# A change to a kernel

A Trainium2 kernel in Tile. Each change is traced through the code before it is run; then its result is given, and at the end why.

## The inputs

From the reference program:

~~~python
kernel_name = 'mk_cond_seq_d2_seqx_r2_79ede9'
~~~

The reference program's inputs, by name, type and shape:

~~~text
x: float32 [64, 128, 512]
cond_2048: float32 [64, 1024]
mask_BxSx1_fk1: float32 [64, 128, 1]
mask_BxS_ff1: float32 [64, 128]
L0_cond_ln_w: float32 [512]
L0_cond_ln_b: float32 [512]
L0_cond_Wq: float32 [512, 512]
L0_cond_bq: float32 [512]
L0_cond_Wk: float32 [512, 512]
L0_cond_bk: float32 [512]
L0_cond_Wv: float32 [512, 512]
L0_cond_bv: float32 [512]
L0_cond_W_emb: float32 [1024, 1024]
L0_cond_b_emb: float32 [1024]
L0_cond_ln2_w: float32 [512]
L0_cond_ln2_b: float32 [512]
L0_cond_W_out: float32 [512, 512]
L0_cond_b_out: float32 [512]
L1_cond_norm_w: float32 [512]
L1_cond_norm_b: float32 [512]
L1_cond_q_w: float32 [512, 512]
L1_cond_q_b: float32 [512]
L1_cond_k_w: float32 [512, 512]
L1_cond_k_b: float32 [512]
L1_cond_v_w: float32 [512, 512]
L1_cond_v_b: float32 [512]
L1_cond_emb_w: float32 [1024, 1024]
L1_cond_emb_b: float32 [1024]
L1_cond_sb_norm_w: float32 [512]
L1_cond_sb_norm_b: float32 [512]
L1_cond_out_w: float32 [512, 512]
L1_cond_out_b: float32 [512]
~~~

## The kernel

This version passes the check below.

~~~python
from contextlib import ExitStack
import concourse.bass as bass
import concourse.tile as tile
from concourse import mybir
from concourse.masks import make_identity
from concourse._compat import with_exitstack
FP = mybir.dt.float32
AF = mybir.ActivationFunctionType
ALU = mybir.AluOpType
AX = mybir.AxisListType
PSUM = bass.MemoryType.PSUM
P = 128
G = 4
EPS = 1e-5
NEG = 1.0e6
_COLS = [
    ("L0_cond_ln_w", 4),
    ("L0_cond_ln_b", 4),
    ("L0_cond_bk", 4),
    ("L0_cond_ln2_w", 4),
    ("L0_cond_ln2_b", 4),
    ("L0_cond_b_emb", 8),
    ("L1_cond_norm_w", 4),
    ("L1_cond_norm_b", 4),
    ("L1_cond_q_b", 4),
    ("L1_cond_k_b", 4),
    ("L1_cond_sb_norm_w", 4),
    ("L1_cond_sb_norm_b", 4),
    ("L1_cond_emb_b", 8),
]
_ROWS = ["L0_cond_bq", "L0_cond_bv", "L0_cond_b_out", "L1_cond_v_b", "L1_cond_out_b"]
_MATS = [
    "L0_cond_Wk",
    "L0_cond_Wq",
    "L0_cond_Wv",
    "L0_cond_W_out",
    "L1_cond_q_w",
    "L1_cond_k_w",
    "L1_cond_v_w",
    "L1_cond_out_w",
]
@with_exitstack
def cond_blocks(ctx: ExitStack, tc: tile.TileContext, a: dict, out: bass.AP):
    nc = tc.nc
    x = a["x"]
    B, S, D = x.shape
    NC = D // P
    H0, D0 = 8, 64
    H1, D1 = 16, 32
    TE = a["cond_2048"].shape[1]
    NT = TE // P
    NG = B // G
    T = G * S
    const = ctx.enter_context(tc.tile_pool(name="const", bufs=1))
    wpool = ctx.enter_context(tc.tile_pool(name="weights", bufs=1))
    ps = ctx.enter_context(tc.tile_pool(name="ps", bufs=4, space=PSUM))
    ps2 = ctx.enter_context(tc.tile_pool(name="ps2", bufs=2, space=PSUM))
    xp = ctx.enter_context(tc.tile_pool(name="xp", bufs=8))
    def load_x(g):
        tiles = []
        for b in range(G):
            xt = xp.tile([P, D], FP, tag="x", name=f"x_{g}_{b}")
            nc.sync.dma_start(xt, x[g * G + b])
            tiles.append(xt)
        return tiles
    def mm_tile(name):
        return ps.tile([P, 512], FP, tag="mm", name=name)
    ident = const.tile([P, P], FP, name="ident")
    make_identity(nc, ident)
    mhalf = const.tile([P, 1], FP, name="mhalf")
    nc.gpsimd.memset(mhalf, -0.5)
    cond = {0: [None, None], 1: [None, None]}
    for layer in (0, 1):
        for i in range(2):
            cond[layer][i] = const.tile([P, NC, B], FP, name=f"cond{layer}{i}")
    mask0T = const.tile([P, B], FP, name="mask0T")
    mask1T = const.tile([P, B], FP, name="mask1T")
    ncols = sum(n for _, n in _COLS)
    cols = const.tile([P, ncols], FP, name="cols")
    col_at, at = {}, 0
    for name, n in _COLS:
        col_at[name] = at
        at += n
    def col(name, c):
        return cols[:, col_at[name] + c : col_at[name] + c + 1]
    def cols_of(name):
        return cols[:, col_at[name] : col_at[name] + NC]
    x_of = {0: load_x(0)}
    w = {}
    for name in _MATS:
        w[name] = wpool.tile([P, NC, D], FP, name=name)
    rows = {}
    for name in _ROWS:
        rows[name] = const.tile([P, D], FP, name=f"row_{name}")
    with tc.tile_pool(name="setup", bufs=1) as sp, tc.tile_pool(name="wemb", bufs=4) as wep:
        vrow = sp.tile([ncols, P], FP, name="vrow")
        for name, n in _COLS:
            nc.scalar.dma_start(
                vrow[col_at[name] : col_at[name] + n, :],
                a[name].rearrange("(c p) -> c p", p=P),
            )
        ce = sp.tile([B, TE], FP, name="ce")
        nc.scalar.dma_start(ce, a["cond_2048"])
        m0 = sp.tile([B, S], FP, name="m0")
        nc.scalar.dma_start(m0, a["mask_BxSx1_fk1"].rearrange("b s o -> b (s o)"))
        m1 = sp.tile([B, S], FP, name="m1")
        nc.scalar.dma_start(m1, a["mask_BxS_ff1"])
        for name in _MATS[:3]:
            nc.sync.dma_start(w[name], a[name].rearrange("(c p) f -> p c f", p=P))
        for name in _ROWS[:3]:
            nc.sync.dma_start(rows[name], a[name].partition_broadcast(P))
        wemb = {}
        for layer, name in ((0, "L0_cond_W_emb"), (1, "L1_cond_emb_w")):
            for kc in range(NT):
                wt = wep.tile([P, 2 * D], FP, tag="wemb", name=f"wemb_{layer}_{kc}")
                nc.scalar.dma_start(wt, a[name][kc * P : (kc + 1) * P, :])
                wemb[layer, kc] = wt
            if layer == 0:
                for name in _MATS[3:]:
                    nc.sync.dma_start(w[name], a[name].rearrange("(c p) f -> p c f", p=P))
                for name in _ROWS[3:]:
                    nc.sync.dma_start(rows[name], a[name].partition_broadcast(P))
        pt = mm_tile("ps_cols")
        nc.tensor.transpose(pt[:, :ncols], vrow, ident[:ncols, :ncols])
        nc.vector.tensor_copy(cols, pt[:, :ncols])
        pt = mm_tile("ps_masks")
        nc.tensor.transpose(pt[:, :B], m0, ident[:B, :B])
        nc.tensor.transpose(pt[:, B : 2 * B], m1, ident[:B, :B])
        nc.vector.tensor_copy(mask0T, pt[:, :B])
        nc.vector.tensor_copy(mask1T, pt[:, B : 2 * B])
        th = sp.tile([B, TE], FP, name="th")
        nc.scalar.activation(th, ce, AF.Tanh, scale=0.5)
        nc.gpsimd.tensor_scalar_mul(ce, ce, 0.5)
        nc.vector.scalar_tensor_tensor(th, th, 1.0, ce, ALU.add, ALU.mult)
        seT = sp.tile([P, NT, B], FP, name="seT")
        pt = mm_tile("ps_seT")
        for kc in range(NT):
            nc.tensor.transpose(
                pt[:, kc * B : (kc + 1) * B], th[:, kc * P : (kc + 1) * P], ident[:B, :B]
            )
        nc.vector.tensor_copy(seT.rearrange("p k b -> p (k b)"), pt[:, : NT * B])
        for layer, lw, lb, be in (
            (0, "L0_cond_ln2_w", "L0_cond_ln2_b", "L0_cond_b_emb"),
            (1, "L1_cond_sb_norm_w", "L1_cond_sb_norm_b", "L1_cond_emb_b"),
        ):
            pe = ps2.tile([P, 2, 512], FP, tag="s", name=f"ps_e{layer}")
            for kc in range(NT):
                for h in range(2):
                    nc.tensor.matmul(
                        pe[:B, h, :],
                        lhsT=seT[:, kc, :],
                        rhs=wemb[layer, kc][:, h * D : (h + 1) * D],
                        start=(kc == 0),
                        stop=(kc == NT - 1),
                    )
            eo = sp.tile([B, 2 * D], FP, tag="eo", name=f"eo{layer}")
            nc.scalar.copy(eo, pe[:B].rearrange("p h f -> p (h f)"))
            pt = mm_tile(f"ps_eT{layer}")
            for c in range(2 * NC):
                nc.tensor.transpose(
                    pt[:, c * B : (c + 1) * B], eo[:, c * P : (c + 1) * P], ident[:B, :B]
                )
            ca, cb = cond[layer]
            for c in range(NC):
                s1 = sp.tile([P, B], FP, tag="s1", name=f"s1_{layer}_{c}")
                s2 = sp.tile([P, B], FP, tag="s2", name=f"s2_{layer}_{c}")
                nc.vector.tensor_scalar(
                    s1, pt[:, c * B : (c + 1) * B], col(be, c), 1.0, ALU.add, ALU.add
                )
                nc.vector.tensor_scalar(
                    s2, pt[:, (NC + c) * B : (NC + c + 1) * B], col(be, NC + c), None, ALU.add
                )
                nc.vector.tensor_scalar(ca[:, c, :], s1, col(lw, c), 0.5, ALU.mult, ALU.mult)
                nc.vector.scalar_tensor_tensor(s2, s1, col(lb, c), s2, ALU.mult, ALU.add)
                nc.vector.tensor_scalar_mul(cb[:, c, :], s2, 0.5)
    p1 = ctx.enter_context(tc.tile_pool(name="p1", bufs=1))
    p2 = ctx.enter_context(tc.tile_pool(name="p2", bufs=2))
    sm = ctx.enter_context(tc.tile_pool(name="sm", bufs=4))
    NBD = 2
    abds = []
    for i in range(NBD):
        t = const.tile([P, NC, P], FP, name=f"abd{i}")
        nc.vector.memset(t, 0.0)
        abds.append(t)
    NV1 = 2
    v1s = []
    for i in range(NV1):
        t = const.tile([P, H1, D1 + 1], FP, name=f"v1_{i}")
        nc.vector.memset(t, 1.0)
        v1s.append(t)
    def normalized(dst, src, name):
        st = sm.tile([P, 6], FP, tag="st", name=f"st_{name}")
        nc.vector.bn_stats(st, src)
        mv = sm.tile([P, 2], FP, tag="mv", name=f"mv_{name}")
        nc.vector.bn_aggr(mv, st)
        r = sm.tile([P, 2], FP, tag="r", name=f"r_{name}")
        nc.gpsimd.tensor_scalar(r[:, 0:1], mv[:, 0:1], -1.0, 0.0, ALU.mult, ALU.add)
        nc.gpsimd.tensor_scalar(mv[:, 1:2], mv[:, 1:2], EPS, 1.0, ALU.add, ALU.mult)
        nc.gpsimd.tensor_tensor(r[:, 1:2], mv[:, 1:2], mhalf, ALU.pow)
        nc.gpsimd.tensor_scalar(dst, src, r[:, 0:1], r[:, 1:2], ALU.add, ALU.mult)
        return dst
    def to_features(src, name):
        pt = mm_tile(f"pt_{name}")
        for c in range(NC):
            cs = slice(c * P, (c + 1) * P)
            nc.tensor.transpose(pt[:, cs], src[:, cs], ident)
        return pt.rearrange("p (c t) -> p c t", c=NC)
    def by_chunk(ap):
        return ap.unsqueeze(2).to_broadcast([P, NC, P])
    def project_tokens(xT, wt, b, name):
        po = mm_tile(name)
        for c in range(NC):
            nc.tensor.matmul(
                po,
                lhsT=xT[:, c, b * P : (b + 1) * P],
                rhs=wt[:, c, :],
                start=(c == 0),
                stop=(c == NC - 1),
            )
        return po
    def project_features(xT, wt, m, name):
        po = mm_tile(name)
        for c in range(NC):
            nc.tensor.matmul(
                po,
                lhsT=wt[:, c, m * P : (m + 1) * P],
                rhs=xT[:, c, :],
                start=(c == 0),
                stop=(c == NC - 1),
            )
        return po
    def mask_bias(ap, g, tag):
        mk = (p1 if tag == "mk0" else p2).tile([P, T], FP, tag=tag, name=f"{tag}_{g}")
        nc.sync.dma_start(mk, ap[g * T : (g + 1) * T].partition_broadcast(P))
        nc.gpsimd.tensor_scalar(mk, mk, -1.0, NEG, ALU.add, ALU.mult)
        return mk
    def block_input(xT, x_b, b, name, lw, lb):
        xh = p2.tile([P, D], FP, tag="xh", name=f"xh{name}")
        pt = to_features(normalized(xh, x_b, f"x{name}"), f"x{name}")
        dst = xT[:, :, b * P : (b + 1) * P]
        nc.vector.tensor_tensor(dst, pt, by_chunk(cols_of(lw)), ALU.mult)
        nc.gpsimd.tensor_tensor(dst, dst, by_chunk(cols_of(lb)), ALU.add)
    def block_output(y, x_b, gb, layer, name, wt, brow):
        nc.gpsimd.tensor_tensor(x_b, x_b, rows[brow], ALU.add)
        pt = to_features(normalized(y, y, f"y{name}"), f"y{name}")
        ca, cb = cond[layer]
        gT = p2.tile([P, NC, P], FP, tag="gT", name=f"gT{name}")
        nc.vector.tensor_tensor(gT, pt, by_chunk(ca[:, :, gb]), ALU.mult)
        nc.gpsimd.tensor_tensor(gT, gT, by_chunk(cb[:, :, gb]), ALU.add)
        t = p2.tile([P, NC, P], FP, tag="tanh", name=f"tanh{name}")
        nc.scalar.activation(t, gT, AF.Tanh)
        nc.vector.scalar_tensor_tensor(gT, t, 1.0, gT, ALU.add, ALU.mult)
        po = project_tokens(gT, wt, 0, f"po{name}")
        nc.vector.tensor_tensor(x_b, po, x_b, ALU.add)
    def block0(xs, g):
        mk = mask_bias(a["mask_BxSx1_fk1"].rearrange("b s o -> (b s o)"), g, "mk0")
        xT = p1.tile([P, NC, T], FP, tag="xT0", name=f"xT0_{g}")
        for b in range(G):
            block_input(xT, xs[b], b, f"0_{g}_{b}", "L0_cond_ln_w", "L0_cond_ln_b")
        kT = p1.tile([P, NC, T], FP, tag="kT0", name=f"kT0_{g}")
        ksum = sm.tile([P, NC, G], FP, tag="ksum", name=f"ksum_{g}", bufs=2)
        for m in range(NC):
            pk = project_features(xT, w["L0_cond_Wk"], m, f"pk0_{g}_{m}")
            nc.vector.scalar_tensor_tensor(
                kT[:, m, :], pk, col("L0_cond_bk", m), mk, ALU.add, ALU.add
            )
            k3 = kT[:, m, :].rearrange("p (b t) -> p b t", b=G)
            mx = sm.tile([P, G], FP, tag="kmx", name=f"kmx_{g}_{m}")
            nc.vector.tensor_reduce(mx, k3, AX.X, ALU.max)
            nc.gpsimd.tensor_tensor(
                k3, k3, mx.unsqueeze(2).to_broadcast([P, G, P]), ALU.subtract
            )
            nc.scalar.activation(kT[:, m, :], kT[:, m, :], AF.Exp)
            nc.vector.tensor_reduce(ksum[:, m, :], k3, AX.X, ALU.add)
        nc.vector.reciprocal(ksum, ksum)
        yield
        for b in range(G):
            n = f"{g}_{b}"
            tok = slice(b * P, (b + 1) * P)
            pq = project_tokens(xT, w["L0_cond_Wq"], b, f"pq0_{n}")
            eq = p2.tile([P, D], FP, tag="eq", name=f"eq_{n}")
            nc.vector.tensor_tensor(eq, pq, rows["L0_cond_bq"], ALU.add)
            q3 = eq.rearrange("p (h d) -> p h d", h=H0)
            mx = sm.tile([P, H0], FP, tag="qmx", name=f"qmx_{n}")
            nc.vector.tensor_reduce(mx, q3, AX.X, ALU.max)
            nc.gpsimd.tensor_tensor(
                q3, q3, mx.unsqueeze(2).to_broadcast([P, H0, D0]), ALU.subtract
            )
            nc.scalar.activation(eq, eq, AF.Exp)
            rq = sm.tile([P, H0], FP, tag="rq", name=f"rq_{n}")
            nc.vector.tensor_reduce(rq, q3, AX.X, ALU.add)
            nc.vector.reciprocal(rq, rq)
            pv = project_tokens(xT, w["L0_cond_Wv"], b, f"pv0_{n}")
            v0 = p2.tile([P, D], FP, tag="v0", name=f"v0_{n}")
            nc.vector.tensor_tensor(v0, pv, rows["L0_cond_bv"], ALU.add)
            nc.scalar.activation(
                v0, v0, AF.Copy, scale=mask0T[:, g * G + b : g * G + b + 1]
            )
            ek = p2.tile([P, D], FP, tag="ek", name=f"ek_{n}")
            pt = mm_tile(f"ptk_{n}")
            for c in range(NC):
                nc.tensor.transpose(pt[:, c * P : (c + 1) * P], kT[:, c, tok], ident)
            nc.scalar.copy(ek, pt)
            eqT = p2.tile([P, D], FP, tag="eqT", name=f"eqT_{n}")
            pt = mm_tile(f"ptq_{n}")
            for c in range(NC):
                nc.tensor.transpose(
                    pt[:, c * P : (c + 1) * P], eq[:, c * P : (c + 1) * P], ident
                )
            nc.scalar.copy(eqT, pt)
            pa = mm_tile(f"pa_{n}")
            for c in range(NC):
                cs = slice(c * P, (c + 1) * P)
                nc.tensor.matmul(pa[:, cs], lhsT=ek[:, cs], rhs=v0[:, cs], start=True, stop=True)
            abd = abds[(g * G + b) % NBD]
            pa3 = pa.rearrange("p (c l) -> p c l", c=NC)
            for j in range(2):
                r = slice(j * D0, (j + 1) * D0)
                nc.vector.tensor_tensor(
                    abd[r, :, r],
                    pa3[r, :, r],
                    ksum[r, :, b : b + 1].to_broadcast([D0, NC, D0]),
                    ALU.mult,
                )
            py = mm_tile(f"py0_{n}")
            for c in range(NC):
                cs = slice(c * P, (c + 1) * P)
                nc.tensor.matmul(py[:, cs], lhsT=eqT[:, cs], rhs=abd[:, c, :], start=True, stop=True)
            y = p2.tile([P, D], FP, tag="y", bufs=3, name=f"y0_{n}")
            nc.vector.tensor_tensor(
                y.rearrange("p (h d) -> p h d", h=H0),
                py.rearrange("p (h d) -> p h d", h=H0),
                rq.unsqueeze(2).to_broadcast([P, H0, D0]),
                ALU.mult,
            )
            block_output(y, xs[b], g * G + b, 0, f"0_{n}", w["L0_cond_W_out"], "L0_cond_b_out")
            yield
    def block1(xs, g):
        mk = mask_bias(a["mask_BxS_ff1"].rearrange("b s -> (b s)"), g, "mk1")
        xT = p1.tile([P, NC, T], FP, tag="xT1", name=f"xT1_{g}")
        for b in range(G):
            block_input(xT, xs[b], b, f"1_{g}_{b}", "L1_cond_norm_w", "L1_cond_norm_b")
        qT = p1.tile([P, NC, T], FP, tag="qT1", name=f"qT1_{g}")
        kT = p1.tile([P, NC, T], FP, tag="kT1", name=f"kT1_{g}")
        for m in range(NC):
            for dst, wn, bn in ((qT, "L1_cond_q_w", "L1_cond_q_b"), (kT, "L1_cond_k_w", "L1_cond_k_b")):
                pj = project_features(xT, w[wn], m, f"pj_{wn}_{g}_{m}")
                nc.scalar.activation(dst[:, m, :], pj, AF.Identity, bias=col(bn, m))
        yield
        for b in range(G):
            n = f"{g}_{b}"
            tok = slice(b * P, (b + 1) * P)
            pv = project_tokens(xT, w["L1_cond_v_w"], b, f"pv1_{n}")
            v1 = v1s[(g * G + b) % NV1]
            vv = v1[:, :, 0:D1]
            nc.vector.tensor_tensor(
                vv,
                pv.rearrange("p (h l) -> p h l", h=H1),
                rows["L1_cond_v_b"].rearrange("p (h l) -> p h l", h=H1),
                ALU.add,
            )
            nc.scalar.activation(vv, vv, AF.Copy, scale=mask1T[:, g * G + b : g * G + b + 1])
            y = p2.tile([P, D], FP, tag="y", bufs=3, name=f"y1_{n}")
            y4 = y.rearrange("p (s r l) -> p r s l", r=4, l=D1)
            for j in range(2):
                pS = ps2.tile([P, 2, 512], FP, tag="s", name=f"pS_{n}_{j}")
                for s in range(NC):
                    for i in range(2):
                        r = slice((2 * j + i) * D1, (2 * j + i + 1) * D1)
                        nc.tensor.matmul(
                            pS[:, i, s * P : (s + 1) * P],
                            lhsT=qT[r, s, tok],
                            rhs=kT[r, s, tok],
                            start=True,
                            stop=True,
                        )
                ss = p2.tile([P, 8, P], FP, tag="ss", bufs=3, name=f"ss_{n}_{j}")
                nc.vector.tensor_tensor(
                    ss,
                    pS.rearrange("p i (s m) -> p (i s) m", m=P),
                    mk[:, tok].unsqueeze(1).to_broadcast([P, 8, P]),
                    ALU.add,
                )
                mx = sm.tile([P, 8], FP, tag="smx", name=f"smx_{n}_{j}")
                nc.vector.tensor_reduce(mx, ss, AX.X, ALU.max)
                nc.gpsimd.tensor_tensor(
                    ss, ss, mx.unsqueeze(2).to_broadcast([P, 8, P]), ALU.subtract
                )
                nc.scalar.activation(ss, ss, AF.Exp)
                pT = p2.tile([P, 8, P], FP, tag="pT", name=f"pT_{n}_{j}")
                for i in range(2):
                    pt = mm_tile(f"ptp_{n}_{j}_{i}")
                    for s in range(NC):
                        nc.tensor.transpose(pt[:, s * P : (s + 1) * P], ss[:, 4 * i + s, :], ident)
                    dst = pT[:, 4 * i : 4 * i + 4, :].rearrange("p s m -> p (s m)")
                    if i == 0:
                        nc.scalar.copy(dst, pt)
                    else:
                        nc.vector.tensor_copy(dst, pt)
                py = mm_tile(f"py1_{n}_{j}")
                py3 = py[:, : 8 * (D1 + 1)].rearrange("p (k l) -> p k l", k=8)
                for i in range(2):
                    for s in range(NC):
                        nc.tensor.matmul(
                            py3[:, 4 * i + s, :],
                            lhsT=pT[:, 4 * i + s, :],
                            rhs=v1[:, 4 * s + 2 * j + i, :],
                            start=True,
                            stop=True,
                        )
                rs = sm.tile([P, 8], FP, tag="rs", name=f"rs_{n}_{j}")
                nc.vector.reciprocal(rs, py3[:, :, D1 : D1 + 1].rearrange("p k o -> p (k o)"))
                nc.vector.tensor_tensor(
                    y4[:, 2 * j : 2 * j + 2, :, :],
                    py3[:, :, 0:D1].rearrange("p (i s) l -> p i s l", i=2),
                    rs.rearrange("p (i s) -> p i s", i=2).unsqueeze(3).to_broadcast([P, 2, NC, D1]),
                    ALU.mult,
                )
            block_output(y, xs[b], g * G + b, 1, f"1_{n}", w["L1_cond_out_w"], "L1_cond_out_b")
            nc.sync.dma_start(out[g * G + b], xs[b])
            yield
    for _ in block0(x_of[0], 0):
        pass
    for g in range(NG):
        steps = [block1(x_of.pop(g), g)]
        if g + 1 < NG:
            x_of[g + 1] = load_x(g + 1)
            steps.insert(0, block0(x_of[g + 1], g + 1))
        for _ in zip(*steps):
            pass
_INS = (
    ["x", "cond_2048", "mask_BxSx1_fk1", "mask_BxS_ff1", "L0_cond_W_emb", "L1_cond_emb_w"]
    + _MATS
    + _ROWS
    + [name for name, _ in _COLS]
)
_OUTS = [((64, 128, 512), "float32")]
def kernel(**inputs):
    import numpy as _np
    import concourse.bacc as _bacc
    import concourse.tile as _tile
    from concourse import mybir as _mybir
    from concourse.bass_utils import run_bass_kernel_spmd as _run
    nc = _bacc.Bacc("TRN2", target_bir_lowering=False, num_devices=1)
    arrays, args = {}, {}
    for name in _INS:
        v = _np.ascontiguousarray(inputs[name])
        arrays[f"in_{name}_dram"] = v
        args[name] = nc.dram_tensor(
            f"in_{name}_dram", v.shape, _mybir.dt.from_np(v.dtype), kind="ExternalInput"
        ).ap()
    outs = [
        nc.dram_tensor(f"out_{i}_dram", shape, _mybir.dt.from_np(_np.dtype(dtype)), kind="ExternalOutput").ap()
        for i, (shape, dtype) in enumerate(_OUTS)
    ]
    with _tile.TileContext(nc) as tc:
        cond_blocks(tc, args, *outs)
    r = _run(nc, [arrays], core_ids=[0])
    return r.results[0]["out_0_dram"]
~~~

## The check

Each version is built for the chip and then run in the instruction-level simulator with its race detector on. The run must end, and the outputs must be finite and agree with the reference within bounds. A version can fail by a data race, a semaphore race, a deadlock, NaN or inf, wrong values, a read of memory that it has not written, or a refusal by the build. The simulator fills memory that was never written with NaN and refuses most reads of bytes that still belong to an earlier tile. Tile gives a tile its slot at its first write; tiles of one tag take their slots in the order in which the code first writes them, while other ready work may be reordered; a deadlock over slots is found when the kernel is built.

## Change 1, to the kernel above

~~~diff
--- before.py
+++ after.py
@@ -64,7 +64,7 @@
             tiles.append(xt)
         return tiles
     def mm_tile(name):
-        return ps.tile([P, 512], FP, tag="mm", name=name)
+        return ps.tile([P, 512], FP, tag="m"+("1" if any(t in name for t in ("py1","pj_","pv1","ptp","po1","pt_y1","pt_x1")) else "0"), bufs=2, name=name)
     ident = const.tile([P, P], FP, name="ident")
     make_identity(nc, ident)
     mhalf = const.tile([P, 1], FP, name="mhalf")
@@ -235,7 +235,7 @@
         nc.gpsimd.tensor_scalar(mk, mk, -1.0, NEG, ALU.add, ALU.mult)
         return mk
     def block_input(xT, x_b, b, name, lw, lb):
-        xh = p2.tile([P, D], FP, tag="xh", name=f"xh{name}")
+        xh = p2.tile([P, D], FP, tag="xh"+name[0], name=f"xh{name}", bufs=2)
         pt = to_features(normalized(xh, x_b, f"x{name}"), f"x{name}")
         dst = xT[:, :, b * P : (b + 1) * P]
         nc.vector.tensor_tensor(dst, pt, by_chunk(cols_of(lw)), ALU.mult)
@@ -244,10 +244,10 @@
         nc.gpsimd.tensor_tensor(x_b, x_b, rows[brow], ALU.add)
         pt = to_features(normalized(y, y, f"y{name}"), f"y{name}")
         ca, cb = cond[layer]
-        gT = p2.tile([P, NC, P], FP, tag="gT", name=f"gT{name}")
+        gT = p2.tile([P, NC, P], FP, tag="gT"+name[0], bufs=2, name=f"gT{name}")
         nc.vector.tensor_tensor(gT, pt, by_chunk(ca[:, :, gb]), ALU.mult)
         nc.gpsimd.tensor_tensor(gT, gT, by_chunk(cb[:, :, gb]), ALU.add)
-        t = p2.tile([P, NC, P], FP, tag="tanh", name=f"tanh{name}")
+        t = p2.tile([P, NC, P], FP, tag="tanh"+name[0], bufs=1, name=f"tanh{name}")
         nc.scalar.activation(t, gT, AF.Tanh)
         nc.vector.scalar_tensor_tensor(gT, t, 1.0, gT, ALU.add, ALU.mult)
         po = project_tokens(gT, wt, 0, f"po{name}")
@@ -326,7 +326,7 @@
             for c in range(NC):
                 cs = slice(c * P, (c + 1) * P)
                 nc.tensor.matmul(py[:, cs], lhsT=eqT[:, cs], rhs=abd[:, c, :], start=True, stop=True)
-            y = p2.tile([P, D], FP, tag="y", bufs=3, name=f"y0_{n}")
+            y = p2.tile([P, D], FP, tag="y0", bufs=2, name=f"y0_{n}")
             nc.vector.tensor_tensor(
                 y.rearrange("p (h d) -> p h d", h=H0),
                 py.rearrange("p (h d) -> p h d", h=H0),
@@ -360,7 +360,7 @@
                 ALU.add,
             )
             nc.scalar.activation(vv, vv, AF.Copy, scale=mask1T[:, g * G + b : g * G + b + 1])
-            y = p2.tile([P, D], FP, tag="y", bufs=3, name=f"y1_{n}")
+            y = p2.tile([P, D], FP, tag="y1", bufs=2, name=f"y1_{n}")
             y4 = y.rearrange("p (s r l) -> p r s l", r=4, l=D1)
             for j in range(2):
                 pS = ps2.tile([P, 2, 512], FP, tag="s", name=f"pS_{n}_{j}")
~~~

### Trace

1. The diff, hunk by hunk.
 - `mm_tile`: the single PSUM tag "mm" (4 bufs) becomes "m0" or "m1", chosen by substring of the name, 2 bufs each.
 - `block_input`: tag "xh" (2 bufs) becomes `"xh"+name[0]`, 2 bufs.
 - `block_output`: "gT" becomes `"gT"+name[0]`, 2 bufs; "tanh" becomes `"tanh"+name[0]`, 1 buf.
 - `block0`: y goes from "y" (3 bufs) to "y0" (2 bufs).
 - `block1`: y goes from "y" to "y1" (2 bufs).

2. PSUM banks. `[P, 512]` fp32 is 2048 bytes, one bank. m0 takes 2 and m1 takes 2. Pool ps2 tag "s" is `[P, 2, 512]`, two banks times 2 bufs, so 4. The total is 8 of 8, as before.

3. Could the name test send one group to an unexpected tag? Setup names (ps_cols, ps_masks, ps_seT, ps_eT0) hold none of the substrings, so m0. `pj_L1_cond_q_w_0_0` is m1. `to_features` makes "pt_x1_0_0" m1 and "pt_x0_0_0" m0. `po1_0_0` is m1, `po0_0_0` m0. ptk, ptq, pa, pq0, pv0, py0 and pk0 are m0. Either tag gives a correct full-bank tile, so no shape depends on the choice.

4. Can two slots of m0 or m1 deadlock? In block0 trip b=0: pq is read by the eq add, pv by the v0 add, ptk and ptq by `nc.scalar.copy`, pa by the two abd multiplies, py by the y multiply. Each reader needs SBUF tiles already written, never a later m0 tile. In block1: pv1 is drained by the `vv` add; ptp i=0 and i=1 are copied into pT; py1 is read by the reciprocal and the y4 multiply, needing only pT and v1. A tag with a single slot at a time would suffice for these chains.

5. Accumulation bits: the groups over c in `project_tokens` each own a bank. The column groups in pa, py and py3 each start and stop in one matmul, so a later clear of bits harms no partial sum.

6. SBUF tags: name[0] is "0" or "1" for both helpers (`f"0_{g}_{b}"`, `f"1_{n}"`). Does tanh with 1 buf block? t is written by the activation and last read by the following `scalar_tensor_tensor`; b=1 writes after b=0's read. That read needs gT, already held. y0/y1 with 2 slots: y is last read by its transposes in `to_features`, so y of b=2 waits only for b=0. No cycle.

7. Space. The tags are now separate, so the late-phase SBUF total is added in bytes per partition.
 const: ident 512, mhalf 32 (padded), cond 4×1024 = 4096, masks 512, cols 60×4 = 240 padded to 256, rows 5×2048 = 10240, abd 2×2048 = 4096, v1 2×16×33×4 = 4224. Sum 23968.
 weights: 8×4×512×4 = 65536.
 xp: 8×2048 = 16384.
 p1: mk0 2048, xT0, kT0, xT1, qT1, kT1 at 8192 each, sum 43008.
 sm: nine tags at 128 each (ksum 2×64, the others 4×32), 1152.

8. Pool p2 before: mk1, xh, gT, tanh, eq, v0, ek, eqT at 4096 each = 32768; y 6144; ss 3×4096 = 12288; pT 8192. Sum 59392. Total before: 23968 + 65536 + 16384 + 43008 + 1152 + 59392 = 209440.

9. Growth: xh0 and xh1 are 4×2048 = 8192 against 4096, +4096. gT0 and gT1 likewise, +4096. tanh0 and tanh1 are 2×2048, unchanged. y0 and y1 are 8192 against 6144, +2048. In all +10240, so p2 is 69632 and the total 219680.

10. The limit. The Trainium skill's SBUF page gives 224 KiB active minus 16 KiB descriptor scratch, about 208 KiB = 212992 bytes. The old 209440 fits with 3552 left. The new 219680 is over by 6688. Could the setup pools be the cause of a misread? They close with their `with` before p1, p2 and sm open, and are not in the sum. Could any tile go uncounted the other way? Padding adds only a few tens of bytes. The overshoot exceeds any rounding here.

11. Weighing: data flow, slot order and banks close in steps 2 to 6. The space excess is independent of schedule and is met during the build, before any instruction runs. The residual doubt is whether the scratch carveout is really withheld, since 219680 would fit in 229376. The forecast is a build refusal for lack of SBUF.

Verdict before the run: the build refuses it (chance of passing: 13 in 100).

### Result

The version was refused by the build.

~~~text
ValueError: Not enough space for pool "p2" with 68 kb per partition, max_allocated=0 in MemoryType.SB. There was 62.4375 kb per partition left
  Pool allocated at kernel.py:177
  line 457, in kernel: cond_blocks(tc, args, *outs)
~~~

## Trying a fix

Steps 9 and 10 found it: "p2" asks 68 kb (69632 bytes), with 62.4375 kb (63936) left; `sm` still needs 1152. The repair must free 6848 bytes. Single slots for each layer's `xh` and `gT` free 8192, keeping the tags separate.

~~~diff
--- before.py
+++ after.py
@@ -236,5 +236,5 @@
         return mk
     def block_input(xT, x_b, b, name, lw, lb):
-        xh = p2.tile([P, D], FP, tag="xh"+name[0], name=f"xh{name}", bufs=2)
+        xh = p2.tile([P, D], FP, tag="xh"+name[0], name=f"xh{name}", bufs=1)
         pt = to_features(normalized(xh, x_b, f"x{name}"), f"x{name}")
         dst = xT[:, :, b * P : (b + 1) * P]
@@ -245,5 +245,5 @@
         pt = to_features(normalized(y, y, f"y{name}"), f"y{name}")
         ca, cb = cond[layer]
-        gT = p2.tile([P, NC, P], FP, tag="gT"+name[0], bufs=2, name=f"gT{name}")
+        gT = p2.tile([P, NC, P], FP, tag="gT"+name[0], bufs=1, name=f"gT{name}")
         nc.vector.tensor_tensor(gT, pt, by_chunk(ca[:, :, gb]), ALU.mult)
         nc.gpsimd.tensor_tensor(gT, gT, by_chunk(cb[:, :, gb]), ALU.add)
~~~

Pool p2 falls to 61440 bytes; with 1152 for `sm`, 1344 of the 63936 remain. The new risk is waiting on single slots. Each `xh` ends at its transposes and each `gT` at its output matmuls, before the next tile of its tag in program order, so no cycle arises. The split PSUM tags stay within eight banks and never need two live tiles of one tag. A pass is likely. Chance of passing: 93 in 100.

The patched version passed the check.

The pass confirms that p2 and `sm` now fit and that single slots for `xh` and `gT` neither deadlock nor spoil values; the patched version was not run on a chip. It cures the fault and keeps every split tag, giving up the second slot that let the `xh` or `gT` tiles of consecutive `b` of one layer overlap. Each hunk frees 4096 of the 6848 bytes, so neither suffices alone. One slot for "y0" and "y1" could replace either hunk, untested.

## Why change 1 failed

A pool reserves, for each tag, `bufs` slots of the largest tile's size, and all open SBUF pools share the bytes of each partition; the Trainium skill's SBUF page gives about 208 KiB of it as usable. Splitting a tag by layer while keeping `bufs` doubles its reservation, whether or not the tiles are ever live together. Before the change the layers shared the slots of "xh", "gT" and "y", and the pool fitted.

On a chip. The build refuses this version, so no program exists and nothing reaches a chip.

The trace in hindsight. The forecast was right; steps 7, 9 and 10 decided it, and their sizes for p2 hold. The tiles listed for the pools opened earlier make 148896 bytes, which from 212992 leaves 64096; the build reports 160 less. Step 10's allowance of "a few tens of bytes" is therefore short if that difference is padding, but the difference is far below the excess. Counting it, step 10's 3552 bytes left before the change are 3392, and its excess of 6688 is 6848. The result settles the doubt of step 11: the unreduced 224 KiB was not available. The pass of the patched version also shows that two slots each for "m0" and "m1" neither deadlock nor spoil values in the simulator.

To carry over. When a change adds or splits pool tags, raises `bufs` or enlarges tiles, sum `bufs` times the largest tile's bytes over the pool's tags. Compare that total with the space that the earlier pools still open leave under about 208 KiB per partition, keeping room for pools opened while this one is open.
